# A change to a kernel

A Trainium2 kernel in raw Bass. Each change is traced through the code before it is run; then its result is given, and at the end why.

## The inputs

From the reference program:

~~~python
kernel_name = 'mk_decoder_postln_d1_seqx_r8_2e30d5'
~~~

The reference program's inputs, by name, type and shape:

~~~text
x: float32 [16, 128, 128]
ctx_1024: float32 [16, 77, 128]
L0_attn_norm_w: float32 [128]
L0_attn_in_proj_w: float32 [772, 128]
L0_attn_conv_w: float32 [512, 4]
L0_attn_conv_b: float32 [512]
L0_attn_A_log: float32 [4]
L0_attn_Dp: float32 [4]
L0_attn_dt_bias: float32 [4]
L0_attn_out_norm_w: float32 [256]
L0_attn_out_proj_w: float32 [128, 256]
L0_xattn_Wq_c: float32 [128, 128]
L0_xattn_bq_c: float32 [128]
L0_xattn_Wk_s: float32 [128, 128]
L0_xattn_bk_s: float32 [128]
L0_xattn_Wv_s: float32 [128, 128]
L0_xattn_bv_s: float32 [128]
L0_xattn_Wq_s: float32 [128, 128]
L0_xattn_bq_s: float32 [128]
L0_xattn_Wk_c: float32 [128, 128]
L0_xattn_bk_c: float32 [128]
L0_xattn_Wv_c: float32 [128, 128]
L0_xattn_bv_c: float32 [128]
L0_xattn_Wg: float32 [128, 256]
L0_xattn_bg: float32 [128]
L0_ffn_gate_W: float32 [128, 8]
L0_ffn_W1: float32 [8, 128, 64]
L0_ffn_b1: float32 [8, 64]
L0_ffn_W2: float32 [8, 64, 128]
L0_ffn_b2: float32 [8, 128]
L0_ffn_Ws1: float32 [128, 64]
L0_ffn_bs1: float32 [64]
L0_ffn_Ws2: float32 [64, 128]
L0_ffn_bs2: float32 [128]
L0_ffn_route_scale: float32 []
~~~

## The kernel

This version passes the check below. Parts that the changes do not touch are left out, as marked.

~~~python
import numpy as np
import concourse.bass as bass
from concourse import mybir
from contextlib import ExitStack
FP32 = mybir.dt.float32
BF16 = mybir.dt.bfloat16
ALU = mybir.AluOpType
ACT = mybir.ActivationFunctionType
AXIS = mybir.AxisListType
NB, L, D = 16, 128, 128
LS = 77
GB = 2
NG = NB // GB
T = GB * L
TS = GB * LS
DI, NH, HD = 256, 4, 64
NC = 4
TAPS = 4
E, HID = 8, 64
NE = E * HID // 128
NT = NE + 1
MAGIC = 12582912.0
FB = 4
NF = NB // FB
NQ = NB // FB
# ... lines 26 to 29 left out
_COLS = [("win", 772), ("wout", 256), ("conv_w", NC * TAPS), ("conv_b", NC),
# ... lines 31 to 33 left out
         ("gate_w", E), ("w1", 512), ("ws1", HID), ("b1", NE), ("bs1", 1),
# ... lines 35 to 38 left out
_CONSTS = [("ident", 128), ("upto", 128), ("after", 128), ("interp", 128), ("sel", (NE + 1) * 128), ("prio", E)]
def _places(cols):
    at, out = 0, {}
    for name, n in cols:
        out[name] = (at, at + n)
        at += n
    return out, at
# ... lines 46 to 59 left out
def build(nc, x, ctxT, wpack, rpack, tpack, cpack, out):
    ctx = ExitStack()
    with ctx:
# ... lines 63 to 66 left out
        def reach(eng, s, n):
            if n > 0:
                eng.wait_ge(s, n)
# ... lines 70 to 72 left out
        def w(name, rows=128):
            a, b = COL[name]
            return W[0:rows, a:b]
# ... lines 76 to 81 left out
        ident, upto, after = c_("ident"), c_("upto"), c_("after")
# ... lines 83 to 114 left out
        x_all = sb("x_all", [128, NB, D])
        x_tok = sb("x_tok", [128, NB, DI])
        z_tok = sb("z_tok", [128, 2 * GB, DI])
        g_all = sb("g_all", [128, 2 * GB, L])
        dt_sp = sb("dt_sp", [128, NB, NH])
        a_dt = sb("a_dt", [128, NB, NH])
        x1 = sb("x1", [128, NB, D])
        x1b = sb("x1b", [128, GB, D])
        x2T = sb("x2T", [128, NB * L])
        x2b = x_all
        logit = sb("logit", [128, NB, E])
# ... lines 126 to 141 left out
        qsT = sb("qsT", [128, NB, PAD + L])
# ... lines 143 to 149 left out
        seg = sb("seg", [128, GB, NH, L])
        ex = sb("ex", [128, GB, NH, L])
# ... lines 152 to 174 left out
        ctx_s = sb("ctx_s", [128, NB * LS])
        p1 = sb("p1", [128, NB * LS])
        p2 = sb("p2", [128, NB * LS])
        vvs = sb("vvs", [LS, NB, 256])
# ... lines 179 to 183 left out
        shift2 = sb("shift2", [LS, NB])
# ... lines 185 to 208 left out
        router_bufs = [sb(f"router_buf{i}", [128, NB, E]) for i in range(6)]
        gT = sb("gT", [3 * E, NB * L], BF16)
        nm3 = sb("nm3", [128, FB])
        sel_bf = sb("sel_bf", [3 * E, (NE + 1) * 128], BF16)
        max1 = sb("max1", [128, NB])
        max2 = sb("max2", [128, NB])
        prio1 = sb("prio1", [128, NB])
        gate3 = sb("gate3", [128, NB, 3 * E], BF16)
# ... lines 217 to 219 left out
        bank = [ctx.enter_context(nc.psum_tensor(f"bank{i}", [128, 512], FP32)) for i in range(8)]
        x0_in = sem("x0_in")
        x_in = [sem(f"x{i}_in") for i in range(1, NQ)]
# ... lines 223 to 226 left out
        r_in = sem("r_in")
        w3_in = sem("w3_in")
        c_in = sem("c_in")
# ... lines 230 to 259 left out
        ztok_ready = sem("ztok_ready")
# ... lines 261 to 279 left out
        (u_ready, ms_ready, amax_ready, fx_ready, qm_ready, diag_ready, q_psum, qt_ready, zx_psum,
         xs_ready, tap0_ready, conv_ready, silu_ready, g_psum, xt_psum, g_ready, xtok_ready, zd_psum, zd_ready,
         v_ready, l_ready, dt_ready) = (sem(n) for n in (
            "u_ready ms_ready amax_ready fx_ready qm_ready diag_ready q_psum qt_ready zx_psum "
            "xs_ready tap0_ready conv_ready silu_ready g_psum xt_psum g_ready xtok_ready zd_psum zd_ready "
            "v_ready l_ready dt_ready").split())
        (seg_ready, udt_ready, ss_psum, ex_ready, m_ready, y_psum, y_ready, msy_ready, yw_ready, amaxy_ready,
         fy_ready, yqm_ready, yqt_psum, yqt_ready, proj_psum, var1_ready, rstd1_ready,
         x1s_ready, x1_ready, x1t_psum, x1t_ready) = (sem(n) for n in (
            "seg_ready udt_ready ss_psum ex_ready m_ready y_psum y_ready msy_ready yw_ready amaxy_ready "
            "fy_ready yqm_ready yqt_psum yqt_ready proj_psum var1_ready rstd1_ready "
            "x1s_ready x1_ready x1t_psum x1t_ready").split())
        (p_psum, vvs_psum, p_ready, vvs_ready, vvc_psum, vvc_ready, s1_psum, s2_psum, nmx1_ready, nmx2_ready,
         e1_ready, e2_ready, e1n_ready, ipn_ready, e1t_psum, w2i_psum, e1t_ready, w2i_ready, o_psum, s2c_ready,
         eg_ready, rs_ready, dif_part, res2_ready, var2_ready, rstd2_ready, x2_ready, x2b_ready, x2t_psum,
         x2t_ready, logit_psum, logit_ready) = (sem(n) for n in (
            "p_psum vvs_psum p_ready vvs_ready vvc_psum vvc_ready s1_psum s2_psum nmx1_ready nmx2_ready "
            "e1_ready e2_ready e1n_ready ipn_ready e1t_psum w2i_psum e1t_ready w2i_ready o_psum s2c_ready "
            "eg_ready rs_ready dif_part res2_ready var2_ready rstd2_ready x2_ready x2b_ready x2t_psum "
            "x2t_ready logit_psum logit_ready").split())
        (gt_psum, gt_ready, h_psum, gb_psum, hid_ready, hs_ready, hg_ready, moe_psum, var3_ready, rstd3_ready,
         yout_ready) = (sem(n) for n in (
            "gt_psum gt_ready h_psum gb_psum hid_ready hs_ready hg_ready moe_psum var3_ready rstd3_ready "
            "yout_ready").split())
        W_FIRST = COL["wq_c"][0]
        N_CONSTS = 9
        W_FFN = COL["gate_w"][0]
        R_FIRST = ROW["norm_w"][1]
        C_FIRST = CST["interp"][0]
        def quad(q):
            return bass.ds(q * FB, FB)
        def slot(g):
            return bass.ds(g % 2 * GB, GB)
        def batch(g, j):
# ... lines 314 to 339 stand in the diff
            sp.dma_start(x_all[:, 0:4, :], x[0:4].rearrange("b l d -> l b d")).then_inc(x0_in, 16)
            sp.dma_start(W[:, 0:W_FIRST], wpack[:, 0:W_FIRST]).then_inc(w_in, 16)
            sp.dma_start(x_all[:, quad(1), :], x[4:8].rearrange("b l d -> l b d")).then_inc(x_in[0], 16)
            sp.dma_start(W[:, W_FIRST:W_FFN], wpack[:, W_FIRST:W_FFN]).then_inc(w2_in, 16)
            sp.dma_start(x_all[:, quad(2), :], x[8:12].rearrange("b l d -> l b d")).then_inc(x_in[1], 16)
            sp.dma_start(ctx_s[:, :], ctxT[:, :]).then_inc(ctx_in, 16)
            sp.dma_start(x_all[:, quad(3), :], x[12:16].rearrange("b l d -> l b d")).then_inc(x_in[2], 16)
            sp.dma_start(W[:, W_FFN:NCOL], wpack[:, W_FFN:NCOL]).then_inc(w3_in, 16)
            for g in range(NF):
                reach(sp, yout_ready, g + 1)
                sp.dma_start(out[bass.ds(g * FB, FB)].rearrange("b l d -> l b d"), y_out).then_inc(out_done, 16)
            reach(sp, out_done, 16 * NF)
        @block.gpsimd
        def _(pool):
# ... lines 354 to 369 left out
            def scaled_input(q):
# ... lines 371 to 376 left out
            def input_rms(q):
# ... lines 378 to 390 left out
                steps.link(pool.tensor_tensor(mid, mid, masks[1], ALU.mult))
                steps.link(pool.tensor_tensor(lo, lo, masks[2], ALU.mult))
                steps.link(pool.tensor_tensor(hi, hi, mid, ALU.add))
                for dst in to:
                    ins = pool.tensor_tensor(dst, hi, lo, ALU.add)
                steps.link(ins)
                pool.sem_inc(done, 1)
            def conv_bias(i):
                pool.wait_ge(t_in, 32)
                pool.wait_ge(c_in, 16)
                split3(bias3[:, :], bias3_rest[:, :], [bias3_bf[:, :]],
                       [c_("ident", 3)[:, i:i + 1].to_broadcast([3, DI]) for i in range(3)], bias3_ready)
            def value_bias(i):
# ... lines 404 to 418 stand in the diff
                    pool.tensor_tensor(u_dt[:, j].rearrange("p (h c) -> p h c", h=NH),
                                       x_tok[:, batch(g, j), :].rearrange("p a (h c) -> p (a h) c", h=NH),
                                       dt_sp[:, batch(g, j), :].rearrange("p a h -> p (a h)").unsqueeze(2)
                                       .to_broadcast([128, NH, HD]), ALU.mult).then_inc(udt_ready, 1)
            def gate_weights(g):
                if g == 0:
                    pool.wait_ge(r_in, 16)
                reach(pool, ztok_ready, g + 1)
                reach(pool, yw_ready, g)
                pool.tensor_tensor(zw[:, :, :], z_tok[:, slot(g), :], r("out_norm_w").unsqueeze(1).to_broadcast([128, GB, DI]),
                                   ALU.mult).then_inc(zw_ready, 1)
            def y_rms(g):
                reach(pool, msy_ready, GB * (g + 1))
# ... lines 432 to 435 left out
            def first_rstd(g):
                reach(pool, var1_ready, g + 1)
                rstd(mv1, rstd1, neg_half[:, 0:GB], eps5_quarter, rstd1_ready)
            def biased_x1(g):
                reach(pool, x1_ready, g + 1)
                reach(pool, rs_ready, g)
                pool.tensor_tensor(x1b[:, :, :], x1[:, group(g), :], r("bv_c").unsqueeze(1).to_broadcast([128, GB, D]),
                                   ALU.add).then_inc(x1b_ready, 1)
            def attention_residual(g):
                reach(pool, s2c_ready, GB * (g + 1))
                reach(pool, x1b_ready, g + 1)
                reach(pool, res2_ready, g)
                pool.tensor_tensor(s2c_x1[:, :, :], s2c[:, :, :], x1b[:, :, :], ALU.add).then_inc(rs_ready, 1)
            def second_rstd(g):
                reach(pool, var2_ready, g + 1)
                rstd(mv2, rstd2, neg_half[:, 0:GB], eps5, rstd2_ready)
            def expert_residual(g):
                reach(pool, x2_ready, g + 1)
# ... lines 454 to 460 stand in the diff
                reach(pool, var3_ready, g + 1)
                reach(pool, yout_ready, g)
                steps.link(pool.tensor_scalar(nm3[:, :], mv3[:, :, 0], -1.0, None, ALU.mult))
                steps.link(pool.tensor_tensor(rstd3[:, :], mv3[:, :, 1], eps5[:, :], ALU.add))
                steps.link(pool.tensor_tensor(rstd3[:, :], rstd3[:, :], neg_half[:, :], ALU.pow))
                pool.tensor_tensor(nm3[:, :], nm3[:, :], rstd3[:, :], ALU.mult).then_inc(rstd3_ready, 1)
        @block.scalar
        def _(act):
            steps = Steps(act, act_steps)
            def rows(a, b):
                return rpack[a:b].rearrange("(a n) -> a n", a=1).to_broadcast([128, b - a])
            act.dma_start(R[:, 0:R_FIRST], rows(0, R_FIRST)).then_inc(r0_in, 16)
            act.dma_start(taps_row[:, :], tpack[0:TAP_ROWS].rearrange("(a n) -> a n", a=1)).then_inc(t_in, 16)
            act.dma_start(bias3[:, :], tpack[TAP_ROWS:TAP_ROWS + DI].rearrange("(a n) -> a n", a=1)
                          .to_broadcast([3, DI])).then_inc(t_in, 16)
            act.dma_start(C[:, 0:C_FIRST], cpack[:, 0:C_FIRST]).then_inc(c_in, 16)
            act.dma_start(R[:, R_FIRST:NROW], rows(R_FIRST, NROW)).then_inc(r_in, 16)
# ... lines 478 to 481 left out
            def scan_rates(i):
                act.wait_ge(r_in, 16)
                act.activation(a_exp[:, :], r("A_log"), ACT.Exp).then_inc(aexp_ready, 1)
# ... lines 485 to 501 left out
            def evacuate_bc(g):
# ... lines 503 to 506 left out
            def first_tap(g):
# ... lines 508 to 510 left out
                for c in range(2):
                    act.activation(acc[:, c, :, :], bank[0][:, c * T:(c + 1) * T].rearrange("p (b l) -> p b l", b=GB),
                                   ACT.Identity, bias=w("conv_b")[:, 2 + c:3 + c],
                                   scale=w("conv_w")[:, (3 + c) * TAPS - 1:(3 + c) * TAPS]).then_inc(tap0_ready, 1)
            def softplus_log(q):
                reach(act, v_ready, q + 1)
                reach(act, dt_ready, q)
                steps.link(act.activation(e_dt[:, :], na_dt[:, :], ACT.Exp))
                act.activation(l_dt[:, :], e_dt[:, :], ACT.Ln, bias=ones[:, 0:1]).then_inc(l_ready, 1)
            def silus(g):
                act.preload_act_table(ACT.Silu)
                reach(act, z_psum, g + 1)
                reach(act, y_ready, g - 1)
                act.activation(z_tok[:, slot(g), :], bank[2][:, :].rearrange("p (b c) -> p b c", b=GB),
                               ACT.Silu).then_inc(ztok_ready, 1)
                reach(act, x_psum, g + 1)
                act.activation(x_tok[:, group(g), :], bank[1][:, :].rearrange("p (b c) -> p b c", b=GB),
                               ACT.Silu).then_inc(xtok_ready, 1)
                reach(act, conv_ready, 2 * (g + 1))
                reach(act, g_psum, g)
                act.activation(xbc[:, :, :, :], acc[:, :, :, :], ACT.Silu).then_inc(silu_ready, 1)
                act.preload_act_table_set("natural_log_exp_and_others")
            def decays(g):
# ... lines 534 to 540 stand in the diff
                reach(act, y_ready, g + 1)
                for j in range(GB):
                    act.activation(junk_y[:, j, :], y[:, j, :], ACT.Square, scale=float(DI ** -0.5),
                                   accum_out=ms_y[:, j:j + 1]).then_inc(msy_ready, 1)
            def y_quantise(g):
                reach(act, fy_ready, g + 1)
                reach(act, yqt_psum, g)
                for j in range(GB):
                    act.activation(y_qm[:, j, :], y_c[:, j, :], ACT.Identity, bias=magic_bias[:, 0:1],
                                   scale=f_y[:, j:j + 1]).then_inc(yqm_ready, 1)
            def y_evacuate(g):
                reach(act, yqt_psum, g + 1)
                reach(act, proj_psum, g)
                act.activation(y_qT[:, :, :, :].rearrange("p b c l -> p (b c l)"),
                               bank[4][:, :], ACT.Identity, bias=neg_magic[:, 0:1]).then_inc(yqt_ready, 1)
            def x1_evacuate(g):
# ... lines 557 to 560 left out
                act.activation(x1T[:, :, :].rearrange("p b l -> p (b l)"), bank[4][:, 0:T], ACT.Copy).then_inc(x1t_ready, 1)
# ... lines 562 to 583 left out
            def first_exps(g):
                reach(act, nmx1_ready, g + 1)
                reach(act, e1n_ready, g)
                for j in range(GB):
                    act.activation(e1[:, j, :], bank[7][:, j * LS:(j + 1) * LS], ACT.Exp, bias=nmx1[:, j:j + 1],
                                   accum_out=den1[:, j:j + 1]).then_inc(e1_ready, 1)
            def second_exps(g):
# ... lines 591 to 593 left out
                for j in range(GB):
                    act.activation(e2[:, j, :], bank[5][0:LS, j * L:(j + 1) * L], ACT.Exp, bias=nmx2[:, j:j + 1],
# ... lines 596 to 600 left out
            def evacuate_e1(g):
                reach(act, e1t_psum, g + 1)
                reach(act, o_psum, GB * g)
                act.activation(e1T[:, :, :].rearrange("p b l -> p (b l)"), bank[7][0:LS, 0:T], ACT.Copy).then_inc(e1t_ready, 1)
            def evacuate_w2(g):
                reach(act, w2i_psum, g + 1)
                reach(act, o_psum, GB * g)
                act.activation(w2i[:, :, :].rearrange("p b l -> p (b l)"), bank[5][:, 0:T], ACT.Copy).then_inc(w2i_ready, 1)
            def mixed(g):
                reach(act, dif_part, GB * g)
                reach(act, rs_ready, g)
                reach(act, res2_ready, g)
                for j in range(GB):
                    reach(act, o_psum, GB * g + j + 1)
                    at = steps.mark(act.activation(eg[:, j, :], bank[6 + j][:, 128:256], ACT.Exp, scale=-1.0))
                    act.activation(s2c[:, j, :], bank[6 + j][:, 256:384], ACT.Copy).then_inc(s2c_ready, 1)
                steps.wait(at)
                steps.link(act.activation(eg[:, :, :], eg[:, :, :], ACT.Ln, bias=ones[:, 0:1]))
                act.activation(gt[:, :, :], eg[:, :, :], ACT.Exp, scale=-1.0).then_inc(gt_att_ready, 1)
# ... lines 620 to 635 stand in the diff
            act.activation(sel_bf[:, :], c_("sel", 3 * E), ACT.Copy).then_inc(sel_ready, 1)
            act.wait_ge(w3_in, 16)
            act.preload_act_table(ACT.Gelu)
            def gates_to_rows(i):
                reach(act, gt_psum, i + 1)
                act.activation(gT[:, i * FT:(i + 1) * FT], bank[4 + i][0:3 * E, :], ACT.Copy).then_inc(gt_ready, 1)
            def hidden(g, t):
                reach(act, h_psum, NT * g + t + 1)
                act.activation(hid[:, t, :], bank[t % 2][:, :], ACT.Gelu, bias=w("b1")[:, t:t + 1]).then_inc(hid_ready, 1)
            def hidden_shared(g):
                reach(act, h_psum, NT * (g + 1))
                act.activation(hid_s[0:HID, :], bank[NE % 2][0:HID, :], ACT.Gelu, bias=w("bs1", HID)).then_inc(hs_ready, 1)
                reach(act, gb_psum, NT * (g + 1))
                act.activation(hid_s[HID:96, :], bank[2 + NE % 2][HID:96, :], ACT.Copy).then_inc(hs_ready, 1)
# ... lines 650 to 675 left out
        def _(dve):
# ... lines 677 to 713 left out
            def attention_weights_end(i):
                dve.wait_ge(a_psum, 1)
                dve.wait_ge(r_in, 16)
# ... lines 717 to 727 left out
            def moments(src, stats_to, mv_to, n):
                for j in range(n):
                    at = steps.mark(dve.bn_stats(stats_to[:, j, :], src[:, j, :]))
                steps.wait(at)
# ... lines 732 to 734 left out
            def centred(dst, src, mv_of, n):
                for j in range(n):
                    at = steps.mark(dve.tensor_scalar(dst[:, j, :], src[:, j, :], mv_of[:, j, 0:1], None, ALU.subtract))
                steps.wait(at)
# ... lines 739 to 760 left out
            def softplus_start(q):
                if q == 0:
                    dve.wait_ge(r_in, 16)
                reach(dve, dt_psum, q + 1)
                reach(dve, dt_ready, q)
# ... lines 766 to 770 left out
            def softplus_end(q):
# ... lines 772 to 776 left out
                dve.scalar_tensor_tensor(a_dt[:, quad(q), :], dt_sp[:, quad(q), :], -1.0,
                                         a_exp[:, :].unsqueeze(1).to_broadcast([128, FB, NH]),
                                         ALU.mult, ALU.mult).then_inc(dt_ready, 1)
# ... lines 780 to 795 left out
            def mask_g(g):
                if g == 0:
                    dve.wait_ge(c_in, 16)
                reach(dve, g_psum, g + 1)
                reach(dve, m_ready, GB * (g - 1))
                dve.tensor_tensor(g_all[:, slot(g), :], bank[0][:, 0:T].rearrange("p (b l) -> p b l", b=GB),
                                  upto.unsqueeze(1).to_broadcast([128, GB, L]), ALU.mult).then_inc(g_ready, 1)
            def decay_gram(g):
                reach(dve, g_ready, g + 1)
                for j in range(GB):
                    reach(dve, ex_ready, GB * g + j + 1)
                    dve.tensor_tensor(ex[:, j], ex[:, j], g_all[:, bass.ds(g % 2 * GB + j, 1), :].to_broadcast([128, NH, L]),
                                      ALU.mult).then_inc(m_ready, 1)
            def gate_y(g):
                reach(dve, y_psum, g + 1)
# ... lines 811 to 832 left out
            def first_residual(g):
# ... lines 834 to 836 left out
                for j in range(GB):
                    at = steps.mark(dve.scalar_tensor_tensor(res1[:, j, :], bank[3][:, j * D:(j + 1) * D],
# ... lines 839 to 841 left out
                steps.wait(at)
                moments(res1, stats1, mv1, GB).then_inc(var1_ready, 1)
# ... lines 844 to 856 left out
            def second_max(g):
                reach(dve, s2_psum, g + 1)
                reach(dve, shift_ready, NQ)
                reach(dve, e2_ready, GB * g)
                steps.link(dve.tensor_reduce(mx2[:, :], bank[5][0:LS, 0:T].rearrange("p (b k) -> p b k", b=GB), AXIS.X,
                                             ALU.max))
                shift = shift2[:, group(g)]
# ... lines 864 to 880 left out
            def difference(g):
                reach(dve, res2_ready, g)
                for j in range(GB):
                    reach(dve, s2c_ready, GB * g + j + 1)
                    dve.tensor_tensor(dif[:, j, :], bank[6 + j][:, 0:D], s2c[:, j, :], ALU.subtract).then_inc(dif_part, 1)
            def blend(g):
                reach(dve, dif_part, GB * (g + 1))
                reach(dve, gt_att_ready, g + 1)
                steps.link(dve.tensor_tensor(dif[:, :, :], dif[:, :, :], gt[:, :, :], ALU.mult))
                reach(dve, rs_ready, g + 1)
                reach(dve, x2_ready, g)
                dve.tensor_tensor(res2[:, :, :], dif[:, :, :], s2c_x1[:, :, :], ALU.add).then_inc(res2_ready, 1)
            def second_moments(g):
                reach(dve, res2_ready, g + 1)
                moments(res2, stats2, mv2, GB).then_inc(var2_ready, 1)
            def second_norm(g):
                reach(dve, rstd2_ready, g + 1)
                reach(dve, x2t_psum, g)
                reach(dve, x2b_ready, g)
                for j in range(GB):
                    ins = dve.tensor_scalar(x2_s[:, j, :], res2[:, j, :], mv2[:, j, 0:1], rstd2[:, j:j + 1],
                                            ALU.subtract, ALU.mult)
# ... lines 903 to 909 stand in the diff
                score, top, first, rest, pick, second = (v[:, b0:b1, :] for v in router_bufs)
                largest1, largest2, largest_prio = (v[:, b0:b1] for v in (max1, max2, prio1))
                bc = lambda v: v.unsqueeze(2).to_broadcast([128, n, E])
                prio = c_("prio").unsqueeze(1).to_broadcast([128, n, E])
                gates = gate3[:, b0:b1, :]
                def do(ins_of):
                    return lambda: steps.link(ins_of())
                def pick_largest(src, largest, mask):
                    return [do(lambda: dve.tensor_reduce(largest, src, AXIS.X, ALU.max)),
                            do(lambda: dve.tensor_tensor(pick, src, bc(largest), ALU.is_equal)),
                            do(lambda: dve.tensor_tensor(pick, pick, prio, ALU.mult)),
                            do(lambda: dve.tensor_reduce(largest_prio, pick, AXIS.X, ALU.max)),
                            do(lambda: dve.tensor_tensor(mask, pick, bc(largest_prio), ALU.is_equal))]
                def begin():
                    dve.wait_ge(score_ready, i + 1)
                    steps.link(dve.tensor_scalar(score, score, 1.0, None, ALU.add))
                return [
                    begin,
                    do(lambda: dve.reciprocal(score, score)),
                    do(lambda: dve.tensor_scalar(score, score, r("route_scale"), None, ALU.mult)),
                    *pick_largest(score, largest1, first),
                    do(lambda: dve.scalar_tensor_tensor(rest, first, -3.0e38, score, ALU.mult, ALU.add)),
                    *pick_largest(rest, largest2, second),
                    do(lambda: dve.tensor_tensor(first, first, second, ALU.add)),
                    do(lambda: dve.tensor_tensor(largest1, largest1, largest2, ALU.add)),
                    do(lambda: dve.reciprocal(largest2, largest1)),
                    do(lambda: dve.tensor_tensor(first, first, score, ALU.mult)),
                    do(lambda: dve.tensor_tensor(top, first, bc(largest2), ALU.mult)),
                    do(lambda: dve.tensor_copy(gates[:, :, 0:E], top)),
                    do(lambda: dve.tensor_tensor(rest, top, gates[:, :, 0:E], ALU.subtract)),
# ... lines 940 to 947 stand in the diff
                (out_weights, 2, 1), (attention_weights_start, 2, 1), (input_scale, 3, NQ), (scaled_q, 3, NQ), (softplus_start, 3, NQ), (softplus_end, 3, NQ),
                (first_norm, 0, NG), (second_max, 0, NG), (decay_gram, 1, NG),
# ... lines 950 to 958 stand in the diff
                    reach(dve, gb_psum, NT * g + t + 1)
                    dve.tensor_tensor(hid[:, t, :], hid[:, t, :], bank[2 + t % 2][:, :], ALU.mult).then_inc(hg_ready, 1)
            def residual(g):
                reach(dve, moe_psum, g + 1)
                reach(dve, yout_ready, g)
                for j in range(FB):
                    at = steps.mark(dve.tensor_tensor(res3[:, j:j + 1, :],
                                                      bank[4 + j][:, 0:D].rearrange("p (a d) -> p a d", a=1),
                                                      x2b[:, bass.ds(g * FB + j, 1), :], ALU.add))
                steps.wait(at)
                dve.sem_inc(res3_ready, 1)
                moments(res3, stats3, mv3, FB).then_inc(var3_ready, 1)
            gate_hidden(0)
# ... lines 972 to 976 left out
        def _(pe):
# ... lines 978 to 981 left out
            def attention_weights(i):
                pe.wait_ge(w2_in, 16)
                pe.wait_ge(c_in, 16)
                for at, lhs, rhs in ((0, w("wk_s"), w("wq_c")), (128, w("wq_s"), w("wk_c")),
                                     (256, w("wv_s"), w("wgT")[:, 0:128]), (384, w("wv_c"), w("wgT")[:, 128:256])):
                    pe.matmul(bank[5][:, at:at + 128], lhs, rhs, start=True, stop=True)
                pe.wait_ge(bcol_ready, 1)
                for at, lhs, rhs in ((0, w("wq_c"), w("bk_s")), (1, w("wk_c"), w("bq_s")),
                                     (2, w("wk_s"), w("bq_c")), (3, w("wq_s"), w("bk_c")),
                                     (4, bq_all[:, 0, :], w("bk_s")), (5, bq_all[:, 1, :], w("bk_c"))):
                    pe.matmul(bank[6][:, 256 + at:257 + at], lhs, rhs, start=True, stop=True)
# ... lines 993 to 1001 left out
            def transpose_q(q):
                if q == 0:
                    pe.wait_ge(c_in, 16)
# ... lines 1005 to 1011 left out
                    pe.wait_ge(win_ready, 1)
                reach(pe, qst_ready, q + 1)
                for j in range(FB):
                    ins = pe.matmul(bank[7][:, j * NH:(j + 1) * NH], qsT[:, q * FB + j, PAD:], win_q[:, 768:772],
                                    start=True, stop=True)
                ins.then_inc(dt_psum, 1)
            def project_bc(g):
                if g == 0:
                    pe.wait_ge(win_ready, 1)
                reach(pe, qst_ready, g // 2 + 1)
                reach(pe, g_ready, g)
                for c in range(2):
                    ins = pe.matmul(bank[0][:, c * T:(c + 1) * T], win_q[:, (2 + c) * 128:(3 + c) * 128],
                                    qsT[:, group(g), PAD:], start=True, stop=True)
# ... lines 1026 to 1032 stand in the diff
                for j in range(GB):
                    o = bank[1][:, j * DI:(j + 1) * DI]
                    pe.matmul(o, ones_bf[:, :], bias3_bf[:, :], start=True, stop=False)
                    for k in range(TAPS):
                        ins = pe.matmul(o, qsT[:, g * GB + j, k:k + L], wtap[:, k, :], start=False, stop=k == TAPS - 1)
                ins.then_inc(x_psum, 1)
            def project_z(g):
# ... lines 1040 to 1046 stand in the diff
                ins.then_inc(z_psum, 1)
            def gram(g):
                reach(pe, silu_ready, g + 1)
                for j in range(GB):
# ... lines 1051 to 1063 stand in the diff
                    pe.matmul(bank[3][:, j * DI:(j + 1) * DI], ident, x_d[:, j, :], start=True, stop=False)
                    reach(pe, udt_ready, GB * g + j + 1)
                    for h in range(NH):
                        o = bank[3][:, j * DI + h * HD:j * DI + (h + 1) * HD]
                        ins = pe.matmul(o, ex[:, j, h, :], u_dt[:, j, h * HD:(h + 1) * HD],
# ... lines 1069 to 1074 stand in the diff
                        ins = pe.transpose(bank[4][:, (2 * j + c) * L:(2 * j + c + 1) * L],
                                           y_qm[:, j, c * 128:(c + 1) * 128], ident)
                ins.then_inc(yqt_psum, 1)
            def project_out(g):
                if g == 0:
                    pe.wait_ge(wout_ready, 1)
                reach(pe, yqt_ready, g + 1)
                for j in range(GB):
                    for c in range(2):
                        ins = pe.matmul(bank[3][:, j * D:(j + 1) * D], y_qT[:, j, c, :], wout_q[:, c, :],
                                        start=c == 0, stop=c == 1)
                ins.then_inc(proj_psum, 1)
            def transpose_x1(g):
                reach(pe, x1_ready, g + 1)
# ... lines 1089 to 1109 left out
            def context_values(q):
                if q == 0:
                    pe.wait_ge(vbias3_ready, 1)
                for i in range(2):
# ... lines 1114 to 1121 left out
                    for j in range(GB):
                        at = (q * FB + i * GB + j) * LS
                        ins = pe.matmul(b[0:LS, j * 256:(j + 1) * 256], ctx_s[:, at:at + LS], wvs[:, :],
                                        start=False, stop=j == GB - 1)
                    ins.then_inc(vvs_psum, 1)
            def first_scores(g):
                reach(pe, dt_ready, NQ)
                reach(pe, x1t_ready, g + 1)
                reach(pe, dif_part, GB * g)
                for j in range(GB):
                    at = (g * GB + j) * LS
                    pe.matmul(bank[7][:, j * LS:(j + 1) * LS], cv1[:, :], ctx_s[:, at:at + LS], start=True, stop=False)
                    ins = pe.matmul(bank[7][:, j * LS:(j + 1) * LS], x1T[:, j, :], p1[:, at:at + LS], start=False, stop=True)
                ins.then_inc(s1_psum, 1)
# ... lines 1136 to 1142 stand in the diff
                ins.then_inc(s2_psum, 1)
# ... lines 1144 to 1150 stand in the diff
            def transpose_e1(g):
                reach(pe, e1n_ready, g + 1)
                for j in range(GB):
                    ins = pe.transpose(bank[7][0:LS, j * L:(j + 1) * L], e1n[:, j, :], ident)
                ins.then_inc(e1t_psum, 1)
            def interpolate(g):
                reach(pe, ipn_ready, g + 1)
                for j in range(GB):
                    ins = pe.matmul(bank[5][:, j * L:(j + 1) * L], e2[:, j, :], ipn[:, j, :], start=True, stop=True)
                ins.then_inc(w2i_psum, 1)
            def attend(g):
                reach(pe, vvc_ready, g + 1)
                reach(pe, e1t_ready, g + 1)
                reach(pe, w2i_ready, g + 1)
                for j in range(GB):
                    b = bank[6 + j]
                    pe.matmul(b[:, 0:256], e1T[:, j, :], vvs[:, g * GB + j, :], start=True, stop=False)
                    pe.matmul(b[:, 128:256], w2i[:, j, :], vvc[:, j, 0:128], start=False, stop=True)
# ... lines 1169 to 1174 stand in the diff
            def router_logits(g):
                if g == 0:
# ... lines 1177 to 1191 stand in the diff
            reach(pe, logit_ready, NG)
            reach(pe, g_ready, NG)
            reach(pe, xtok_ready, NG)
# ... lines 1195 to 1200 stand in the diff
                    reach(pe, res3_ready, NF - 1)
                for j in range(FB):
                    ins = pe.matmul(bank[4 + i][0:3 * E, j * L:(j + 1) * L],
                                    gate3[:, i * FB + j, :], ident_bf[:, :], start=True, stop=True)
                ins.then_inc(gt_psum, 1)
            def up_hidden(g, t):
                if t >= 2:
                    reach(pe, hid_ready, NE * g + t - 1)
                elif t == 1:
                    reach(pe, hid_ready, NE * g)
                else:
                    reach(pe, hs_ready, 2 * g)
                m, lhs = (128, w("w1")[:, t * 128:(t + 1) * 128]) if t < NE else (HID, w("ws1"))
                pe.matmul(bank[t % 2][0:m, :], lhs, x2T[:, bass.ds(g * FT, FT)],
# ... lines 1215 to 1256 left out
def kernel(**inputs):
# ... lines 1258 to 1273 left out
    w2s[HID:HID + E] = a["ffn_b2"]
    parts = {
        "win": _np.concatenate([w_in[DI:DI + 512], w_in[:DI], w_in[DI + 512:]]).T,
        "wout": tiles(a["attn_out_proj_w"].T),
        "conv_w": tiles(a["attn_conv_w"]), "conv_b": tiles(a["attn_conv_b"][:, None]),
        "wq_c": a["xattn_Wq_c"], "wk_s": a["xattn_Wk_s"], "wq_s": a["xattn_Wq_s"], "wk_c": a["xattn_Wk_c"],
        "wv_s": a["xattn_Wv_s"], "wv_sT": a["xattn_Wv_s"].T, "wv_c": a["xattn_Wv_c"], "wv_cT": a["xattn_Wv_c"].T,
        "wgT": tiles(a["xattn_Wg"].T),
# ... lines 1282 to 1284 left out
        "gate_w": a["ffn_gate_W"], "w1": a["ffn_W1"].transpose(1, 0, 2).reshape(D, E * HID), "ws1": a["ffn_Ws1"],
        "b1": tiles(a["ffn_b1"].reshape(-1, 1)), "bs1": column(a["ffn_bs1"]),
        "w2": tiles(a["ffn_W2"].reshape(E * HID, D)), "w2s": w2s,
    }
    wpack = _np.concatenate([parts[n] for n, _ in _COLS], axis=1)
# ... lines 1290 to 1295 left out
    rpack = _np.concatenate([rows[n] for n, _ in _ROWS])
# ... lines 1297 to 1306 left out
    for part in range(3):
        for e in range(E):
            sel[part * E + e, e * HID // 128, e * HID % 128:e * HID % 128 + HID] = 1
            sel[part * E + e, NE, HID + e] = 1
    prio = _np.broadcast_to(_np.arange(E, 0, -1).astype(f32), (128, E))
    cpack = _np.concatenate([_np.eye(128, dtype=f32), (i[:, None] <= i[None, :]).astype(f32),
                             (i[:, None] > i[None, :]).astype(f32), interp, sel.reshape(128, -1), prio], axis=1)
    tpack = _np.concatenate([a["attn_conv_w"][:DI].T.reshape(-1), a["attn_conv_b"][:DI]])
    arrays = {"x": a["x"], "ctxT": a["ctx_1024"].transpose(2, 0, 1).reshape(D, NB * LS),
# ... lines 1316 to 1322 left out
    args.append(nc.dram_tensor("out", (NB, L, D), FP32, kind="ExternalOutput").ap())
# ... lines 1324 to 1326 left out
~~~

## The check

Each version is built for the chip and then run in the instruction-level simulator with its race detector on. The run must end, and the outputs must be finite and agree with the reference within bounds. A version can fail by a data race, a semaphore race, a deadlock, NaN or inf, wrong values, a read of memory that it has not written, or a refusal by the build. The simulator fills memory that was never written with NaN and refuses most reads of bytes that still belong to an earlier tile.

## Change 1, to the kernel above

~~~diff
--- before.py
+++ after.py
@@ -314,26 +314,13 @@
             return bass.ds(g * GB + j, 1)
         def group(g):
             return bass.ds(g * GB, GB)
-        def main_loop(blocks, before=None, last_extras=()):
-            def step(k):
+        def main_loop(blocks):
+            first = -max(lead for _, lead, _ in blocks)
+            last = max(n - lead for _, lead, n in blocks)
+            for k in range(first, last):
                 for fn, lead, n in blocks:
                     if 0 <= k + lead < n:
                         fn(k + lead)
-            def last_step():
-                mine = [fn for fn, lead, _ in blocks if lead == 0]
-                at, first = 0, len(mine) // 3
-                for i, fn in enumerate(mine):
-                    if i >= first:
-                        upto = -(-len(last_extras) * (i + 1 - first) // (len(mine) - first))
-                        for extra in last_extras[at:upto]:
-                            extra()
-                        at = upto
-                    fn(NG - 1)
-            for k in range(-max(lead for _, lead, _ in blocks), NG - 1):
-                if before and k in before:
-                    before[k]()
-                step(k)
-            last_step()
         block = ctx.enter_context(nc.Block())
         @block.sync
         def _(sp):
@@ -404,15 +391,22 @@
                 pool.wait_ge(vbias_ready, 1)
                 split3(vbias3[:, :], bias3_rest[:, :], [vbias3_bf[:, j, :] for j in range(GB)],
                        [c_("ident", 3)[:, i:i + 1].to_broadcast([3, DI]) for i in range(3)], vbias3_ready)
-            def scan_inputs(g):
+            def segments(g):
+                if g == 0:
+                    pool.wait_ge(c_in, 16)
                 reach(pool, dt_ready, g // 2 + 1)
-                reach(pool, ss_psum, GB * g)
-                reach(pool, y_psum, g)
-                reach(pool, xtok_ready, g + 1)
-                for j in range(GB):
+                for j in range(GB):
+                    reach(pool, ss_psum, GB * (g - 1) + j + 1)
                     pool.tensor_tensor(seg[:, j], upto.unsqueeze(1).to_broadcast([128, NH, L]),
                                        a_dt[:, batch(g, j), :].rearrange("p a h -> p (a h)").unsqueeze(2)
                                        .to_broadcast([128, NH, L]), ALU.mult).then_inc(seg_ready, 1)
+            def scan_inputs(g):
+                if g == 0:
+                    pool.wait_ge(r_in, 16)
+                reach(pool, dt_ready, g // 2 + 1)
+                reach(pool, y_psum, g)
+                reach(pool, xtok_ready, g + 1)
+                for j in range(GB):
                     pool.tensor_tensor(x_d[:, j].rearrange("p (h c) -> p h c", h=NH),
                                        x_tok[:, batch(g, j), :].rearrange("p a (h c) -> p (a h) c", h=NH),
                                        r("Dp").unsqueeze(2).to_broadcast([128, NH, HD]), ALU.mult).then_inc(xd_ready, 1)
@@ -454,7 +448,7 @@
                 pool.tensor_tensor(x2b[:, group(g), :], x2_s[:, :, :],
                                    r("bs2").unsqueeze(1).to_broadcast([128, GB, D]), ALU.add).then_inc(x2b_ready, 1)
             main_loop([
-                (scaled_input, 3, NQ), (input_rms, 3, NQ), (conv_bias, 3, 1), (value_bias, 1, 1), (first_rstd, 0, NG), (scan_inputs, 1, NG),
+                (scaled_input, 3, NQ), (input_rms, 3, NQ), (conv_bias, 3, 1), (value_bias, 1, 1), (first_rstd, 0, NG), (segments, 1, NG), (scan_inputs, 1, NG),
                 (gate_weights, 2, NG), (biased_x1, 0, NG),
                 (y_rms, 1, NG), (attention_residual, 0, NG), (second_rstd, 0, NG), (expert_residual, 0, NG)])
             for g in range(0, NF):
@@ -534,7 +528,7 @@
                 reach(act, y_psum, g)
                 for j in range(GB):
                     reach(act, ss_psum, GB * g + j + 1)
-                    act.activation(ex[:, j].rearrange("p h l -> p (h l)"), bank[3 + j][:, :], ACT.Exp).then_inc(ex_ready, 1)
+                    act.activation(ex[:, j].rearrange("p h l -> p (h l)"), bank[1 + j][:, :], ACT.Exp).then_inc(ex_ready, 1)
             def y_square(g):
                 reach(act, ty_ready, g)
                 reach(act, msy_ready, GB * g)
@@ -620,16 +614,17 @@
             def x2_evacuate(g):
                 reach(act, x2t_psum, g + 1)
                 act.activation(x2T[:, bass.ds(g * T, T)], bank[5][:, 0:T], ACT.Copy).then_inc(x2t_ready, 1)
+            def scores_first(i):
+                router_scores(0, NB - FB)
             def router_scores(b0, b1):
                 reach(act, logit_ready, (b1 - 1) // GB + 1)
                 act.activation(router_bufs[0][:, b0:b1, :], logit[:, b0:b1, :], ACT.Exp, scale=-1.0).then_inc(score_ready, 1)
             main_loop([
                 (mean_square, 3, NQ), (scan_rates, 3, 1), (quantise, 3, NQ), (evacuate_q, 3, NQ), (softplus_log, 3, NQ), (keys_even, 1, 2), (values_even, 1, 2), (keys_odd, 1, 2), (values_odd, 1, 2),
-                (evacuate_bc, 2, NG), (first_tap, 2, NG), (x1_evacuate, 0, NG), (decays, 1, NG),
+                (decays, 1, NG), (evacuate_bc, 2, NG), (first_tap, 2, NG), (x1_evacuate, 0, NG),
                 (second_exps, 0, NG), (first_exps, 0, NG), (token_values, 0, NG),
                 (y_square, 1, NG), (evacuate_w2, 0, NG), (evacuate_e1, 0, NG), (silus, 2, NG), (mixed, 0, NG),
-                (y_quantise, 1, NG), (y_evacuate, 1, NG), (x2_evacuate, 0, NG)],
-                last_extras=[lambda: router_scores(0, NB - FB)])
+                (y_quantise, 1, NG), (y_evacuate, 1, NG), (x2_evacuate, -1, NG), (scores_first, -7, 1)])
             router_scores(NB - FB, NB)
             act.wait_ge(c2_in, 16)
             act.activation(ident_bf[:, :], ident, ACT.Copy).then_inc(ident_ready, 1)
@@ -903,7 +898,7 @@
                 ins.then_inc(x2_ready, 1)
             def router_logits(g):
                 reach(dve, logit_psum, g + 1)
-                dve.tensor_copy(logit[:, group(g), :], bank[6][:, 0:GB * E].rearrange("p (b e) -> p b e", e=E))\
+                dve.tensor_copy(logit[:, group(g), :], bank[5][:, T:T + GB * E].rearrange("p (b e) -> p b e", e=E))\
                    .then_inc(logit_ready, 1)
             def router(i, b0, b1):
                 n = b1 - b0
@@ -940,8 +935,18 @@
                     do(lambda: dve.tensor_copy(gates[:, :, E:2 * E], rest)),
                     do(lambda: dve.tensor_tensor(pick, rest, gates[:, :, E:2 * E], ALU.subtract)),
                     lambda: dve.tensor_copy(gates[:, :, 2 * E:3 * E], pick).then_inc(gate_ready, 1)]
-            def dve_main_end():
-                for piece in router(1, NB - FB, NB):
+            first_router = router(0, 0, NB - FB)
+            def router_a(i):
+                for piece in first_router[0:6]:
+                    piece()
+            def router_b(i):
+                for piece in first_router[6:12]:
+                    piece()
+            def router_c(i):
+                for piece in first_router[12:18]:
+                    piece()
+            def router_d(i):
+                for piece in first_router[18:]:
                     piece()
             main_loop([
                 (attention_weights_end, 1, 1), (weight_sums, 3, 1), (input_stats, 3, NQ), (weight_scales, 3, 1), (in_weights, 3, 1), (tap_weights, 3, 1),
@@ -950,9 +955,10 @@
                 (first_max, 0, NG), (taps_bc, 2, NG), (gate_y, 1, NG), (second_weights, 0, NG), (first_weights, 0, NG),
                 (y_stats, 1, NG), (difference, 0, NG), (y_scale, 1, NG), (blend, 0, NG),
                 (second_moments, 0, NG), (mask_g, 2, NG), (second_norm, 0, NG),
-                (first_residual, 1, NG), (router_logits, 0, NG)],
-                last_extras=router(0, 0, NB - FB))
-            dve_main_end()
+                (first_residual, 1, NG), (router_logits, -1, NG), (router_a, -8, 1),
+                (router_b, -8, 1), (router_c, -8, 1), (router_d, -8, 1)])
+            for piece in router(1, NB - FB, NB):
+                piece()
             def gate_hidden(g):
                 for t in range(NE):
                     reach(dve, hid_ready, NE * g + t + 1)
@@ -1026,7 +1032,7 @@
                 ins.then_inc(bc_psum, 1)
             def convolve_x(g):
                 reach(pe, qst_ready, g // 2 + 1)
-                reach(pe, xtok_ready, g)
+                reach(pe, ex_ready, GB * g - 1)
                 if g == 0:
                     pe.wait_ge(wtap_ready, 2)
                     pe.wait_ge(bias3_ready, 1)
@@ -1040,7 +1046,7 @@
                 if g == 0:
                     pe.wait_ge(win_ready, 1)
                 reach(pe, qst_ready, g // 2 + 1)
-                reach(pe, ztok_ready, g)
+                reach(pe, ex_ready, GB * g)
                 for j in range(GB):
                     ins = pe.matmul(bank[2][:, j * DI:(j + 1) * DI], qsT[:, g * GB + j, PAD:], win_q[:, 512:768],
                                     start=True, stop=True)
@@ -1051,13 +1057,13 @@
                     ins = pe.matmul(bank[0][:, j * L:(j + 1) * L], xbc[:, 0, j, :], xbc[:, 1, j, :], start=True, stop=True)
                 ins.then_inc(g_psum, 1)
             def log_decays(g):
-                reach(pe, var1_ready, g)
-                reach(pe, x1t_ready, g)
-                for j in range(GB):
+                for j in range(GB):
+                    reach(pe, ztok_ready if j else xtok_ready, g + 1)
                     reach(pe, seg_ready, GB * g + j + 1)
-                    pe.matmul(bank[3 + j][:, :], after, seg[:, j].rearrange("p h l -> p (h l)"),
+                    pe.matmul(bank[1 + j][:, :], after, seg[:, j].rearrange("p h l -> p (h l)"),
                               start=True, stop=True).then_inc(ss_psum, 1)
             def scan_out(g):
+                reach(pe, var1_ready, g)
                 for j in range(GB):
                     reach(pe, xd_ready, GB * g + j + 1)
                     reach(pe, m_ready, GB * g + j + 1)
@@ -1069,6 +1075,7 @@
                                         start=False, stop=h == NH - 1)
                 ins.then_inc(y_psum, 1)
             def transpose_y(g):
+                reach(pe, x1t_ready, g)
                 reach(pe, yqm_ready, GB * (g + 1))
                 for j in range(GB):
                     for c in range(2):
@@ -1136,7 +1143,7 @@
             def second_scores(g):
                 reach(pe, vvs_ready, 2 * NQ)
                 reach(pe, x1t_ready, g + 1)
-                reach(pe, x2t_ready, g)
+                reach(pe, logit_ready, g - 1)
                 for j in range(GB):
                     at = (g * GB + j) * LS
                     ins = pe.matmul(bank[5][0:LS, j * L:(j + 1) * L], p2[:, at:at + LS], x1T[:, j, :], start=True, stop=True)
@@ -1144,7 +1151,7 @@
             def token_products(g):
                 reach(pe, x1t_ready, g + 1)
                 reach(pe, vvs_ready, 2 * NQ)
-                reach(pe, logit_ready, g)
+                reach(pe, dif_part, GB * g)
                 for j in range(GB):
                     ins = pe.matmul(bank[6][:, j * 256:(j + 1) * 256], x1T[:, j, :], wvc[:, :], start=True, stop=True)
                 ins.then_inc(vvc_psum, 1)
@@ -1169,6 +1176,7 @@
                     pe.matmul(b[:, 256:384], w2i[:, j, :], vvc[:, j, 128:256], start=True, stop=True).then_inc(o_psum, 1)
             def transpose_x2(g):
                 reach(pe, x2_ready, g + 1)
+                reach(pe, w2i_ready, min(g + 2, NG))
                 for j in range(GB):
                     ins = pe.transpose(bank[5][:, j * L:(j + 1) * L], x2_s[:, j, :], ident)
                 ins.then_inc(x2t_psum, 1)
@@ -1177,15 +1185,15 @@
                     pe.wait_ge(w3_in, 16)
                 reach(pe, x2t_ready, g + 1)
                 for j in range(GB):
-                    ins = pe.matmul(bank[6][:, j * E:(j + 1) * E], x2T[:, (g * GB + j) * L:(g * GB + j + 1) * L], w("gate_w"), start=True, stop=True)
+                    ins = pe.matmul(bank[5][:, T + j * E:T + (j + 1) * E], x2T[:, (g * GB + j) * L:(g * GB + j + 1) * L], w("gate_w"), start=True, stop=True)
                 ins.then_inc(logit_psum, 1)
             main_loop([
                 (weight_sum, 3, 1), (tap_rows, 3, 1), (attention_weights, 2, 1), (transpose_q, 3, NQ), (project_dt, 3, NQ), (keys_even, 1, 2), (values_even, 1, 2), (keys_odd, 1, 2), (values_odd, 1, 2),
-                (project_bc, 2, NG), (convolve_x, 2, NG), (project_z, 2, NG), (transpose_x1, 0, NG),
-                (second_scores, 0, NG), (log_decays, 1, NG), (first_scores, 0, NG), (scan_out, 1, NG),
+                (log_decays, 1, NG), (project_bc, 2, NG), (convolve_x, 2, NG), (project_z, 2, NG), (transpose_x1, 0, NG),
+                (second_scores, 0, NG), (first_scores, 0, NG), (scan_out, 1, NG),
                 (token_products, 0, NG), (interpolate, 0, NG), (transpose_e1, 0, NG),
                 (attend, 0, NG), (gram, 2, NG), (transpose_y, 1, NG), (project_out, 1, NG),
-                (transpose_x2, 0, NG), (router_logits, 0, NG)])
+                (transpose_x2, -1, NG), (router_logits, -1, NG)])
             pe.wait_ge(ident_ready, 1)
             pe.wait_ge(sel_ready, 1)
             reach(pe, x2t_ready, NG)
@@ -1195,6 +1203,7 @@
             reach(pe, x1t_ready, NG)
             reach(pe, dif_part, NB)
             reach(pe, w2i_ready, NG)
+            reach(pe, ex_ready, NB)
             def gates_to_rows(i, part):
                 pe.wait_ge(gate_ready, part)
                 if i == NF - 1:
~~~

### Trace

Step 1. Hunks in order.
- `main_loop`: plain range from -max(lead) to max(n - lead); extras dropped.
- Pool: `scan_inputs` is split into `segments` (seg, c_in, dt_ready, ss_psum, seg_ready) and `scan_inputs` (x_d, u_dt, r_in, y_psum, xtok_ready); the Pool list follows.
- ACT: `decays` reads banks 1+j instead of 3+j and moves earlier; `x2_evacuate` gets lead -1; `scores_first` has lead -7.
- DVE: `router_logits` reads bank 5 at columns 256..271, lead -1; the first router becomes four blocks, lead -8.
- PE: `convolve_x` waits ex_ready 2g-1 and `project_z` 2g; `log_decays` writes banks 1+j after xtok/ztok; `scan_out` takes the var1_ready wait, `transpose_y` the x1t_ready wait.
- PE: `second_scores` waits logit_ready g-1, `token_products` dif_part 2g; `transpose_x2` also waits w2i_ready; logits go to bank 5; list reordered; ex_ready NB in the tail.

Step 2. Loop ranges, with NG=8. Every engine starts at k=-3. PE and ACT have n - lead = 9 from the x2 blocks, so their last k is 8. DVE has 9 from `router_logits` and from `router_a` (1+8). Pool ends at k=7, with all leads nonnegative. Every block runs for all its indices. `router_a..d` run at k=8 and `scores_first` at k=7.

Step 3. Banks 1 and 2. At step k PE issues log_decays(k+1), project_bc(k+2), convolve_x(k+2), project_z(k+2).
- k=-2: convolve_x(0) and project_z(0); ex_ready targets are -1 and 0, so no wait. Silus(0) reads bank 2, then bank 1.
- k=-1: log_decays(0) writes bank 1 after xtok_ready 1 and bank 2 after ztok_ready 1. decays(0) gives ex_ready 1 and 2. convolve_x(1) waits 1, project_z(1) waits 2.
- k=6: log_decays(7) waits 8 on both; the tail waits ex_ready 16 before reusing banks 1 and 2.
Each write thus follows the last ACT read of that bank. The width is NH*L = 512 fp32, one bank exactly.

Step 4. Do the waits removed from `log_decays` leave banks 3 or 4 open? Bank 3: scan_out(k+1) follows project_out(k), which first_residual(k) reads; var1_ready k+1 comes after those reads and their moments. Bank 4: transpose_y(k+1) follows transpose_x1(k), and x1t_ready k+1 is waited. transpose_x1(k) follows transpose_y(k), whose evacuation project_out(k) already awaited through yqt_ready. In scan_out, group j=0 ends before j=1's start clears the bank's bits. Both banks are covered.

Step 5. Bank 5 in step k: second_scores(k), interpolate(k), transpose_x2(k-1), router_logits(k-1).
- second_scores(k) waits logit_ready k-1: DVE has copied logits up to k-2, the newest PE has written. router_logits(k-2) itself waited x2t_ready k-1, so the transpose was evacuated too.
- transpose_x2(k-1) waits w2i_ready min(k+1, 8), meaning evacuate_w2(k) has read the bank. At k=1 this is 2; at k=8 it is 8.
- router_logits(k-1) waits x2t_ready k, then writes columns 256..271, inside 512. DVE reads them after logit_psum k.
- Tail: logit_ready 8 closes the last read.
All writes at those columns are complete single matmuls, so no partial sum is lost to a start flag.

Step 6. Bank 6: token_products(k) waits dif_part 2k. difference(k-1) waited s2c_ready for each j. Can the earlier ACT read for `eg` still be outstanding on bank 6 or 7? The old x2t_ready wait covered it transitively. Now transpose_x1(k) waits x1_ready k+1, produced by DVE first_norm(k), later in DVE order than blend(k-1), which waited gt_att_ready k. ACT signals that only after `steps.wait(at)` and the Ln/Exp chain. Since transpose_x1 precedes both products on PE, the suspicion closes there.

Step 7. Pool split. segments(g), j: ss_psum 2(g-1)+j+1 protects seg[:, j] from log_decays(g-1). Targets at g=0 are -1 and 0, at g=1 1 and 2, at g=7 13 and 14. `upto` sits before "interp" in C and c_in is waited at 16; Dp is covered by r_in 16. x_d and u_dt are protected by y_psum g. seg_ready still rises twice per group and log_decays waits 2g+j+1. Operands are all in SBUF, so GpSimd may take them.

Step 8. Deadlock, step k. Pool reaches segments(k+1) after first_rstd(k), whose var1_ready comes from DVE step k-1. PE log_decays(k+1) needs silus(k+1), ACT step k-1. ACT decays(k+1) needs y_psum k+1, PE step k-1. From step k, convolve_x(k+2) needs only those decays. DVE second_max(k), ahead of decay_gram(k+1), needs second_scores(k); PE's path to it needs DVE for first_norm(k), which comes earlier on DVE. No loop here.

Step 9. The delayed x2 path. second_norm(g) on DVE waits x2t_psum g, from transpose_x2(g-1) late in PE step g. PE must first pass gram(g+2), transpose_y(g+1), project_out(g+1). These need taps_bc, gate_y and y_scale on DVE, all listed before second_norm. w2i_ready g+1 needs second_weights(g), also before it. ACT gets to y_quantise after mixed(g), which wants res2_ready g and rs_ready g from step g-1. DVE router_logits(k-1) comes last and needs ACT x2_evacuate(k-1), reached after y_evacuate(k+1). second_scores(k+1) needs logit_ready k from the end of DVE step k. The chain advances.

Step 10. x2_s reuse: second_norm(g) waits x2t_psum g and x2b_ready g, both counting readers of group g-1. x2T and logit have a place per group, so the delay overwrites nothing.

Step 11. Router. scores_first at k=7 waits logit_ready (11)//2+1 = 6, reached in DVE step 6. It increments score_ready to 1; the later call gives 2, after logit_ready 8, which DVE issues at k=8 before router_a. Pieces: 3+5+1+5+10 = 24; slices 0:6, 6:12, 12:18, 18: cover each once, in order. The second router uses columns 12:16 and waits score_ready 2; gate_ready still gets 1 and 2. `scores_first` names `router_scores` before its def, but it is resolved at call time. The DVE wait for the second part of C is not printed; these blocks run no earlier than the last-step extras did.

Step 12. The banks of `transpose_q` and the context products are left out. PE waits qst_ready in project_dt before log_decays, and ACT runs its keys/values blocks before decays. The printed lines show no conflict.

Step 13. Weighing: no fault was found. The riskiest access is transpose_x2(k-1) plus logits in bank 5, between interpolate(k) and second_scores(k+1); it is closed by `reach(pe, w2i_ready, min(g + 2, NG))` and `reach(pe, logit_ready, g - 1)`. Remaining doubt lies in unprinted bank choices. The forecast is a pass.

Verdict before the run: it passes the check (chance of passing: 88 in 100).

### Result

The version failed with a data race.

~~~text
PsumBankConflict: PSUM bank conflict (core 0): PE WRITE(bank5) and the earlier DVE READ(bank5) both use PSUM bank 5, partitions 0-31, and nothing orders them: the earlier instruction is DVE instruction #525 and engine PE is only synchronized with DVE instructions through #524.
Prior Instruction I-2422 : DVE TensorCopy wait:S[logit_psum]>=7 out=[dt.float32@logit_set+96:[[128, 128], [1, 16]]] in=[dt.float32@bank5_set+256:[[512, 128], [1, 16]]]  update:S[logit_ready]++1
Current Instruction I-3568 :  PE Matmult wait:S[w2i_ready]>=8 out=[dt.float32@bank5_set:[[512, 128], [1, 128]]] in=[dt.float32@C_set:[[1160, 128], [1, 128]], dt.float32@x2_s_set:[[256, 128], [1, 128]]] start_tensor_calc=True stop_tensor_calc=True is_transpose=True tile_size=(128, 128) tile_position=(0, 0) 
~~~

## Trying a fix

The message pairs the DVE copy of `router_logits(6)` (`logit_psum>=7`, output at 96 = 6*16, bank 5 from column 256) with the PE transpose whose wait is `w2i_ready>=8`. DVE is known only through #524, the copy is #525. Moving `transpose_x2` to lead -1 gives it a step k=8. In steps 1 to 7 `second_scores(k)` runs first and waits `logit_ready` k-1, but it has no index 8. So `transpose_x2(7)` waits only `x2_ready` 8, raised by `second_norm(7)`, which DVE lists before `router_logits(6)`, and `w2i_ready` 8. Neither covers that copy. Disjoint columns do not help, since the bank is shared. The repair must supply `logit_ready` g before `transpose_x2(g)` writes; placed in the block, it holds at every index. PE `router_logits(7)` follows and is covered too.

~~~diff
--- before.py
+++ after.py
@@ -1178,4 +1178,5 @@
                 reach(pe, x2_ready, g + 1)
                 reach(pe, w2i_ready, min(g + 2, NG))
+                reach(pe, logit_ready, g)
                 for j in range(GB):
                     ins = pe.transpose(bank[5][:, j * L:(j + 1) * L], x2_s[:, j, :], ident)
~~~

For g=7 the wait is `logit_ready` 7, which counts the copy named in the message. For g from 1 to 6 `second_scores(g+1)` has already waited the same count, and g=0 adds none. No cycle appears: the copy of group 6 needs `logit_psum` 7, issued in PE step 7, before this wait. The tail has its own waits for banks 1, 2, 5 and 6. Doubt remains about left-out tail lines and a fault hidden behind this one. Chance of passing: 90 in 100.

The patched version passed the check.

The run confirms that one added wait removes the reported conflict and that no second fault shows in the simulator; the patched version was not run on a chip. `reach(pe, logit_ready, g)` cures the fault: it asks for 7 at g=7, repeats counts already waited for at g from 1 to 6, and adds no wait at g=0. The forecast's doubt about left-out tail lines did not materialise in this run.

## Why change 1 failed

In the kernel before the change the logits lay in bank 6, behind `reach(pe, logit_ready, g)` in `token_products` and `reach(pe, logit_ready, NG)` in the tail.

The rule is on the Trainium skill's PSUM page: a TensorE write and a VectorE read on one bank and quadrant at once raise PSUM_COLLISION, even at disjoint columns, and the read mostly gets wrong data. On a chip the copied logits could be wrong whenever the two accesses overlap (inferred, not run).

The trace in hindsight. Step 5 went wrong. It took the wait of `second_scores(k)` for logit_ready k-1 as cover for every `transpose_x2(k-1)`, although that holds only while `second_scores` runs. It evaluated k=8 only for w2i_ready ("at k=8 it is 8") and never asked which wait orders the copy of logits 6. Its tail line, logit_ready 8, stands after `transpose_x2(7)`.

Step 2 had already found PE's last k to be 8, and the PE list of the change prints `(second_scores, 0, NG)` and `(transpose_x2, -1, NG)`. Listing the PE blocks of k=8 leaves only the two x2 blocks, and the last logit_ready value waited for before them is 6 where 7 is needed.

Step 13 named the right access but closed it with `reach(pe, logit_ready, g - 1)`, a wait absent at k=8.

To carry over. When a block is delayed by a step in a software-pipelined loop, list which blocks still run in the added last step, and recheck every reuse of a buffer or PSUM bank whose ordering came from a wait inside a neighbouring block that has already ended. Check PSUM by bank and quadrant, not by column.
